# A change to a kernel

A Trainium2 kernel in Tile for eight cores. Each change is traced through the code before it is run; then its result is given, and at the end why.

## The inputs

From the reference program:

~~~python
kernel_name = 'mk_cond_resid_d4_seqx_r4_45e015'
~~~

The reference program's inputs, by name, type and shape, before any split over the cores:

~~~text
x: bfloat16 [2, 1024, 256]
cond_1024: bfloat16 [2, 256]
L0_cond_W_q: bfloat16 [256, 256]
L0_cond_b_q: bfloat16 [256]
L0_cond_W_kv: bfloat16 [256, 512]
L0_cond_b_kv: bfloat16 [512]
L0_cond_no_op_k: bfloat16 [1, 16, 1, 16]
L0_cond_no_op_v: bfloat16 [1, 16, 1, 16]
L0_cond_W_proj: bfloat16 [256, 256]
L0_cond_b_proj: bfloat16 [256]
L1_cond_router_w: bfloat16 [8, 256]
L1_cond_router_t_w: bfloat16 [8, 256]
L1_cond_router_bias: bfloat16 [8]
L1_cond_sw1: bfloat16 [512, 256]
L1_cond_sw3: bfloat16 [512, 256]
L1_cond_sw2: bfloat16 [256, 512]
L1_cond_rw1: bfloat16 [8, 128, 256]
L1_cond_rw2: bfloat16 [8, 256, 128]
L2_cond_weight_matrix: bfloat16 [512, 256]
L2_cond_W_proj: bfloat16 [256, 256]
L2_cond_b_proj: bfloat16 [256]
L3_cond_Wx: bfloat16 [256, 1024]
L3_cond_Wh: bfloat16 [256, 1024]
L3_cond_b: bfloat16 [1024]
~~~

## The kernel

This version passes the check below.

~~~python
import concourse.bass as bass
import concourse.tile as tile
from concourse import mybir
BF = mybir.dt.bfloat16
F32 = mybir.dt.float32
U32 = mybir.dt.uint32
AF = mybir.ActivationFunctionType
OP = mybir.AluOpType
NC = 8
TB = 128
def input_shard_spec():
    return {"x": (None, ("core_a", "core_b", "hbm"), None)}
def prologue(tc, ins, sb, xz, x3t, condT, ident_bf):
    nc = tc.nc
    with tc.sbuf_pool(name="pw", bufs=1) as pw, tc.sbuf_pool(name="pk", bufs=3) as pk, \
            tc.psum_pool(name="pp", bufs=6) as pp, tc.psum_pool(name="pa", bufs=1) as pa:
        def ps(shape, dt=F32):
            return pp.tile(shape, dt, name="ps")
        dq = [nc.sync, nc.scalar]
        nq = [0]
        def load(out, in_):
            dq[nq[0] % 2].dma_start(out=out, in_=in_)
            nq[0] += 1
        def wload(name, key, pat, **kw):
            ap = ins[key].rearrange(pat, **kw)
            t = pw.tile(list(ap.shape), BF, name=name)
            load(t[:], ap)
            return t
        xin = pw.tile([128, 2, 256], BF, name="xin")
        load(xin[:], ins["x"].rearrange("b t d -> t b d"))
        Wq = wload("Wq", "L0_cond_W_q", "(m p) n -> p m n", p=128)
        sw1 = wload("sw1", "L1_cond_sw1", "(a p) d -> p a d", p=128)
        sw3 = wload("sw3", "L1_cond_sw3", "(a p) d -> p a d", p=128)
        rw1 = wload("rw1", "L1_cond_rw1", "e p d -> p e d")
        Wkv = wload("Wkv", "L0_cond_W_kv", "(m p) n -> p m n", p=128)
        Wpr = wload("Wpr", "L0_cond_W_proj", "(m p) n -> p m n", p=128)
        sw2 = wload("sw2", "L1_cond_sw2", "(a p) h -> p a h", p=128)
        rw2 = wload("rw2", "L1_cond_rw2", "e (a p) h -> p e a h", p=128)
        Wm = wload("Wm", "L2_cond_weight_matrix", "(m p) n -> p m n", p=128)
        Wp2 = wload("Wp2", "L2_cond_W_proj", "(m p) n -> p m n", p=128)
        Wx = wload("Wx", "L3_cond_Wx", "(m p) n -> p m n", p=128)
        rtw = wload("rtw", "L1_cond_router_w", "e d -> e d")
        rttw = wload("rttw", "L1_cond_router_t_w", "e d -> e d")
        rows = pw.tile([24, 128], BF, name="rows")
        vecs = [("L0_cond_b_q", 2), ("L0_cond_b_kv", 4), ("L0_cond_b_proj", 2), ("L2_cond_b_proj", 2), ("L3_cond_b", 8)]
        r0 = 0
        col = {}
        for k, n in vecs:
            load(rows[r0:r0 + n, :], ins[k].rearrange("(m p) -> m p", p=128))
            col[k] = r0
            r0 += n
        for k in ("L0_cond_no_op_k", "L0_cond_no_op_v"):
            load(rows[r0:r0 + 2, :], ins[k].rearrange("a (m h) b d -> (a m b) (h d)", m=2))
            col[k] = r0
            r0 += 2
        crow = pw.tile([4, 128], BF, name="crow")
        for m in range(2):
            load(crow[2 * m:2 * m + 2, :], ins["cond_1024"][:, 128 * m:128 * m + 128])
        rb = pw.tile([128, 8], BF, name="rb")
        load(rb[:], ins["L1_cond_router_bias"].unsqueeze(0).partition_broadcast(128) if False else
             ins["L1_cond_router_bias"].rearrange("(o e) -> o e", o=1).to_broadcast([128, 8]))
        ident = pw.tile([128, 128], F32, name="ident")
        nc.gpsimd.memset(ident[:], 1.0)
        nc.gpsimd.affine_select(out=ident[:], in_=ident[:], pattern=[[-1, 128]], compare_op=OP.is_equal, fill=0.0, base=0, channel_multiplier=1)
        nc.vector.tensor_copy(ident_bf[:], ident[:])
        mask = pw.tile([128, 8], F32, name="mask")
        nc.gpsimd.memset(mask[:], 1.0)
        nc.gpsimd.affine_select(out=mask[:], in_=mask[:], pattern=[[-16, 8]], compare_op=OP.is_ge, fill=0.0, base=0, channel_multiplier=1)
        nc.gpsimd.affine_select(out=mask[:], in_=mask[:], pattern=[[16, 8]], compare_op=OP.is_ge, fill=0.0, base=15, channel_multiplier=-1)
        iot = pw.tile([128, 8], F32, name="iot")
        nc.gpsimd.iota(iot[:], pattern=[[1, 8]], base=0, channel_multiplier=0, allow_small_or_imprecise_dtypes=True)
        sel8 = pw.tile([8, 8, 128], BF, name="sel8")
        nc.vector.tensor_copy(sel8[:], ident[0:8, 0:8].unsqueeze(2).to_broadcast([8, 8, 128]))
        ones = pw.tile([1, 128], BF, name="ones")
        nc.vector.memset(ones[:], 1.0)
        ct = ps([128, 64], BF)
        nc.tensor.transpose(ct[:, 0:22], rows[0:22, :], ident_bf[0:22, 0:22])
        nc.tensor.transpose(ct[:, 24:28], crow[:], ident_bf[0:4, 0:4])
        cols = pw.tile([128, 24], F32, name="cols")
        nc.vector.tensor_copy(cols[:, 0:22], ct[:, 0:22])
        nc.vector.tensor_copy(condT[:], ct[:, 24:28].rearrange("p (m b) -> p m b", m=2))
        def c(k, i):
            return cols[:, col[k] + i:col[k] + i + 1]
        xT = pw.tile([128, 2, 256], F32, name="xT")
        xTb = pw.tile([128, 2, 256], BF, name="xTb")
        xp = ps([128, 2, 256], BF)
        for m in range(2):
            for b in range(2):
                nc.tensor.transpose(xp[:, m, 128 * b:128 * b + 128], xin[:, b, 128 * m:128 * m + 128], ident_bf[:])
        nc.vector.tensor_copy(xTb[:], xp[:])
        nc.scalar.copy(xT[:], xp[:])
        kvp = ps([128, 4, 2])
        for j in range(4):
            for m in range(2):
                nc.tensor.matmul(kvp[:, j, :], lhsT=Wkv[:, m, 128 * j:128 * j + 128], rhs=condT[:, m, :], start=(m == 0), stop=(m == 1))
        kvd = pw.tile([128, 4, 2], F32, name="kvd")
        off = pw.tile([128, 4], F32, name="off")
        nc.vector.tensor_sub(off[:, 0:2], cols[:, col["L0_cond_b_kv"]:col["L0_cond_b_kv"] + 2], cols[:, col["L0_cond_no_op_k"]:col["L0_cond_no_op_k"] + 2])
        nc.vector.tensor_sub(off[:, 2:4], cols[:, col["L0_cond_b_kv"] + 2:col["L0_cond_b_kv"] + 4], cols[:, col["L0_cond_no_op_v"]:col["L0_cond_no_op_v"] + 2])
        nc.vector.tensor_tensor(kvd[:], kvp[:], off[:].unsqueeze(2).to_broadcast([128, 4, 2]), OP.add)
        Kd = pw.tile([128, 2, 2, 16], BF, name="Kd")
        Vd = pw.tile([128, 2, 2, 16], BF, name="Vd")
        nc.vector.memset(Kd[:], 0.0)
        nc.vector.memset(Vd[:], 0.0)
        for b in range(2):
            for m in range(2):
                nc.vector.tensor_scalar(Kd[:, b, m, 8 * m:8 * m + 8], mask[:], kvd[:, m, b:b + 1], None, OP.mult)
                nc.vector.tensor_scalar(Vd[:, b, m, 8 * m:8 * m + 8], mask[:], kvd[:, 2 + m, b:b + 1], None, OP.mult)
        v0 = pw.tile([128, 2], BF, name="v0")
        nc.vector.tensor_copy(v0[:], cols[:, col["L0_cond_no_op_v"]:col["L0_cond_no_op_v"] + 2])
        PV = pw.tile([16, 2, 256], BF, name="PV")
        for b in range(2):
            pv = ps([16, 256])
            for m in range(2):
                nc.tensor.matmul(pv[:], lhsT=Vd[:, b, m, :], rhs=Wpr[:, m, :], start=(m == 0), stop=(m == 1))
            nc.vector.tensor_copy(PV[:, b, :], pv[:])
        oc = ps([128, 2])
        for j in range(2):
            for m in range(2):
                nc.tensor.matmul(oc[:, j:j + 1], lhsT=Wpr[:, m, 128 * j:128 * j + 128], rhs=v0[:, m:m + 1], start=(m == 0), stop=(m == 1))
        ocol = pw.tile([128, 2], F32, name="ocol")
        nc.vector.tensor_tensor(ocol[:], oc[:], cols[:, col["L0_cond_b_proj"]:col["L0_cond_b_proj"] + 2], OP.add)
        qT = pw.tile([128, 2, 256], BF, name="qT")
        for j in range(2):
            q = ps([128, 256])
            for m in range(2):
                nc.tensor.matmul(q[:], lhsT=Wq[:, m, 128 * j:128 * j + 128], rhs=xTb[:, m, :], start=(m == 0), stop=(m == 1))
            nc.scalar.activation(qT[:, j, :], q[:], AF.Identity, bias=c("L0_cond_b_q", j))
        w1 = pw.tile([16, 256], BF, name="w1")
        sc = ps([16, 256])
        for b in range(2):
            for m in range(2):
                nc.tensor.matmul(sc[:, 128 * b:128 * b + 128], lhsT=Kd[:, b, m, :], rhs=qT[:, m, 128 * b:128 * b + 128], start=(m == 0), stop=(m == 1))
        nc.scalar.activation(w1[:], sc[:], AF.Sigmoid)
        x1 = pw.tile([128, 2, 256], F32, name="x1")
        x1b = pw.tile([128, 2, 256], BF, name="x1b")
        for j in range(2):
            a = ps([128, 256])
            for b in range(2):
                nc.tensor.matmul(a[:, 128 * b:128 * b + 128], lhsT=PV[:, b, 128 * j:128 * j + 128], rhs=w1[:, 128 * b:128 * b + 128], start=True, stop=True)
            nc.vector.scalar_tensor_tensor(x1[:, j, :], a[:], ocol[:, j:j + 1], xT[:, j, :], OP.add, OP.add)
        nc.vector.tensor_copy(x1b[:], x1[:])
        def transposed(name, blocks):
            n = len(blocks)
            t = pw.tile([128, n, 128], BF, name=name)
            for i0 in range(0, n, 8):
                w = min(8, n - i0)
                p = ps([128, 8, 128], BF)
                for i in range(w):
                    nc.tensor.transpose(p[:, i, :], blocks[i0 + i], ident_bf[:])
                if (i0 // 8) % 2 == 0:
                    nc.vector.tensor_copy(t[:, i0:i0 + w, :], p[:, 0:w, :])
                else:
                    nc.scalar.copy(t[:, i0:i0 + w, :], p[:, 0:w, :])
            return t
        s1T = transposed("s1T", [sw1[:, a, 128 * m:128 * m + 128] for a in range(4) for m in range(2)])
        s3T = transposed("s3T", [sw3[:, a, 128 * m:128 * m + 128] for a in range(4) for m in range(2)])
        r1T = transposed("r1T", [rw1[:, e, 128 * m:128 * m + 128] for e in range(8) for m in range(2)])
        s2T = transposed("s2T", [sw2[:, m, 128 * a:128 * a + 128] for a in range(4) for m in range(2)])
        r2T = transposed("r2T", [rw2[:, e, m, :] for e in range(8) for m in range(2)])
        rp = ps([128, 2, 16], BF)
        for m in range(2):
            nc.tensor.transpose(rp[:, m, 0:8], rtw[:, 128 * m:128 * m + 128], ident_bf[0:8, 0:8])
            nc.tensor.transpose(rp[:, m, 8:16], rttw[:, 128 * m:128 * m + 128], ident_bf[0:8, 0:8])
        rT = pw.tile([128, 2, 8], F32, name="rT")
        rtT = pw.tile([128, 2, 8], BF, name="rtT")
        nc.vector.tensor_copy(rT[:], rp[:, :, 0:8])
        nc.vector.tensor_copy(rtT[:], rp[:, :, 8:16])
        tb = pw.tile([1, 2, 8], F32, name="tb")
        onesf = pw.tile([1, 128], F32, name="onesf")
        nc.vector.memset(onesf[:], 1.0)
        for b in range(2):
            tp = ps([1, 8])
            for m in range(2):
                nc.tensor.matmul(tp[:], lhsT=condT[:, m, b:b + 1], rhs=rtT[:, m, :], start=(m == 0), stop=(m == 1))
            nc.vector.tensor_copy(tb[:, b, :], tp[:])
        combT = pw.tile([8, 256], BF, name="combT")
        for b in range(2):
            lg = ps([128, 8])
            for m in range(2):
                nc.tensor.matmul(lg[:], lhsT=x1[:, m, 128 * b:128 * b + 128], rhs=rT[:, m, :], start=(m == 0), stop=False)
            nc.tensor.matmul(lg[:], lhsT=onesf[:], rhs=tb[:, b, :], start=False, stop=True)
            s = pk.tile([128, 8], F32, name="s")
            nc.scalar.activation(s[:], lg[:], AF.Sigmoid)
            se = pk.tile([128, 8], F32, name="se")
            nc.vector.tensor_add(se[:], s[:], rb[:])
            oh = []
            for i in range(2):
                mx = pk.tile([128, 8], F32, name="mx")
                ix = pk.tile([128, 8], U32, name="ix")
                nc.vector.max(mx[:], se[:])
                nc.vector.max_index(ix[:], mx[:], se[:])
                ixf = pk.tile([128, 1], F32, name="ixf")
                nc.vector.tensor_copy(ixf[:], ix[:, 0:1])
                o = pk.tile([128, 8], F32, name=f"oh{i}")
                nc.vector.tensor_scalar(o[:], iot[:], ixf[:], None, OP.is_equal)
                oh.append(o)
                if i == 0:
                    se2 = pk.tile([128, 8], F32, name="se")
                    nc.vector.scalar_tensor_tensor(se2[:], o[:], -1e30, se[:], OP.mult, OP.add)
                    se = se2
            tk = pk.tile([128, 8], F32, name="tk")
            nc.vector.tensor_add(tk[:], oh[0][:], oh[1][:])
            ssel = pk.tile([128, 8], F32, name="ssel")
            nc.vector.tensor_mul(ssel[:], s[:], tk[:])
            den = pk.tile([128, 4], F32, name="den")
            nc.vector.reduce_sum(den[:, 0:1], ssel[:], mybir.AxisListType.X)
            nc.vector.tensor_scalar(den[:, 1:2], den[:, 0:1], 1e-9, None, OP.add)
            nc.vector.reciprocal(den[:, 2:3], den[:, 1:2])
            nc.vector.tensor_scalar(den[:, 3:4], den[:, 0:1], 1e-9, None, OP.is_gt)
            nc.vector.tensor_mul(den[:, 2:3], den[:, 2:3], den[:, 3:4])
            nc.vector.tensor_scalar(den[:, 3:4], den[:, 3:4], -0.5, 0.5, OP.mult, OP.add)
            g1 = pk.tile([128, 8], F32, name="g1")
            nc.vector.tensor_scalar(g1[:], ssel[:], den[:, 2:3], None, OP.mult)
            comb = pk.tile([128, 8], F32, name="comb")
            nc.vector.scalar_tensor_tensor(comb[:], tk[:], den[:, 3:4], g1[:], OP.mult, OP.add)
            cp = ps([8, 128])
            nc.tensor.transpose(cp[:], comb[:], ident[:])
            nc.vector.tensor_copy(combT[:, 128 * b:128 * b + 128], cp[:])
        hs = pw.tile([128, 4, 256], BF, name="hs")
        for a in range(4):
            u = ps([128, 2, 256])
            for m in range(2):
                nc.tensor.matmul(u[:, 0, :], lhsT=s1T[:, 2 * a + m, :], rhs=x1b[:, m, :], start=(m == 0), stop=(m == 1))
            for m in range(2):
                nc.tensor.matmul(u[:, 1, :], lhsT=s3T[:, 2 * a + m, :], rhs=x1b[:, m, :], start=(m == 0), stop=(m == 1))
            sg = pk.tile([128, 256], F32, name="sg")
            nc.scalar.activation(sg[:], u[:, 0, :], AF.Sigmoid)
            t1 = pk.tile([128, 256], F32, name="t1")
            nc.vector.tensor_mul(t1[:], sg[:], u[:, 0, :])
            nc.vector.tensor_mul(hs[:, a, :], t1[:], u[:, 1, :])
        hr = pw.tile([128, 8, 256], BF, name="hr")
        for e in range(8):
            u = ps([128, 2, 256])
            for m in range(2):
                nc.tensor.matmul(u[:, 0, :], lhsT=r1T[:, 2 * e + m, :], rhs=x1b[:, m, :], start=(m == 0), stop=(m == 1))
            nc.tensor.matmul(u[:, 1, :], lhsT=sel8[:, e, :], rhs=combT[:], start=True, stop=True)
            ge = pk.tile([128, 256], F32, name="ge")
            nc.scalar.activation(ge[:], u[:, 0, :], AF.Gelu)
            nc.vector.tensor_mul(hr[:, e, :], ge[:], u[:, 1, :])
        x2 = pw.tile([128, 2, 256], F32, name="x2")
        x2b = pw.tile([128, 2, 256], BF, name="x2b")
        for j in range(2):
            y = pa.tile([128, 256], F32, name=f"y{j}")
            for a in range(4):
                nc.tensor.matmul(y[:], lhsT=s2T[:, 2 * a + j, :], rhs=hs[:, a, :], start=(a == 0), stop=False)
            for e in range(8):
                nc.tensor.matmul(y[:], lhsT=r2T[:, 2 * e + j, :], rhs=hr[:, e, :], start=False, stop=(e == 7))
            nc.vector.scalar_tensor_tensor(x2[:, j, :], y[:], 1.0 / 3.0, x1[:, j, :], OP.mult, OP.add)
        nc.vector.tensor_copy(x2b[:], x2[:])
        up = ps([128, 2, 2])
        for j in range(2):
            for m in range(2):
                nc.tensor.matmul(up[:, j, :], lhsT=Wp2[:, m, 128 * j:128 * j + 128], rhs=condT[:, m, :], start=(m == 0), stop=(m == 1))
        uT = pw.tile([128, 2, 2], BF, name="uT")
        for j in range(2):
            nc.scalar.activation(uT[:, j, :], up[:, j, :], AF.Gelu, bias=c("L2_cond_b_proj", j))
        cu = ps([128, 2, 2])
        for j in range(2):
            for m in range(2):
                nc.tensor.matmul(cu[:, j, :], lhsT=Wm[:, m, 128 * j:128 * j + 128], rhs=uT[:, m, :], start=(m == 0), stop=(m == 1))
        cuT = pw.tile([128, 2, 2], F32, name="cuT")
        nc.vector.tensor_copy(cuT[:], cu[:])
        x3 = pw.tile([128, 2, 256], F32, name="x3")
        x3b = pw.tile([128, 2, 256], BF, name="x3b")
        for j in range(2):
            y = ps([128, 256])
            for m in range(2):
                nc.tensor.matmul(y[:], lhsT=Wm[:, 2 + m, 128 * j:128 * j + 128], rhs=x2b[:, m, :], start=(m == 0), stop=(m == 1))
            for b in range(2):
                nc.vector.scalar_tensor_tensor(x3[:, j, 128 * b:128 * b + 128], y[:, 128 * b:128 * b + 128], cuT[:, j, b:b + 1], x2[:, j, 128 * b:128 * b + 128], OP.add, OP.add)
        nc.vector.tensor_copy(x3b[:], x3[:])
        order = [1, 0, 3, 2]
        for gi, g in enumerate(order):
            for k in range(2):
                y = ps([128, 256])
                j = 2 * g + k
                for m in range(2):
                    nc.tensor.matmul(y[:], lhsT=Wx[:, m, 128 * j:128 * j + 128], rhs=x3b[:, m, :], start=(m == 0), stop=(m == 1))
                dst = xz[:].rearrange("p (t g k b) -> p g k b t", t=TB, g=4, k=2)[:, gi, k]
                src = y[:].rearrange("p (b t) -> p b t", b=2)
                if k == 0:
                    nc.vector.tensor_scalar(dst, src, c("L3_cond_b", j), None, OP.add)
                else:
                    nc.scalar.activation(dst, src, AF.Identity, bias=c("L3_cond_b", j))
        for b in range(2):
            y = ps([128, 256])
            for j in range(2):
                nc.tensor.transpose(y[:, 128 * j:128 * j + 128], x3[:, j, 128 * b:128 * b + 128], ident[:])
            nc.vector.tensor_copy(x3t[:, 256 * b:256 * b + 256], y[:])
def kernel(tc: tile.TileContext, ins: dict, outs: list) -> None:
    nc = tc.nc
    out = outs[0]
    pid = nc.partition_id()
    with tc.sbuf_pool(name="sb", bufs=1) as sb:
        Wh = sb.tile([128, 2, 1024], BF, name="Wh")
        nc.gpsimd.dma_start(out=Wh[:], in_=ins["L3_cond_Wh"].rearrange("(m p) n -> p m n", p=128))
        ident_bf = sb.tile([128, 128], BF, name="ident_bf")
        condT = sb.tile([128, 2, 2], BF, name="condT")
        xz = sb.tile([128, TB * 16], BF, name="xz")
        x3t = sb.tile([128, 512], F32, name="x3t")
        exz = sb.tile([128, NC, TB * 16], BF, name="exz")
        ex3 = sb.tile([128, NC, 512], F32, name="ex3")
        prologue(tc, ins, sb, xz, x3t, condT, ident_bf)
        with tc.collective(replica_groups=[list(range(NC))], shared_outs=[exz[:], ex3[:]], sems=1) as cc:
            (recv,) = cc.sems
            n = cc.remote_dma_broadcast_einops(exz[:], xz[:], remote_sem=recv, repeat="R p f -> S p R f")
            n += cc.remote_dma_broadcast_einops(ex3[:], x3t[:], remote_sem=recv, repeat="R p f -> S p R f")
            cc.wait_inc(recv, n, acquire=[exz[:], ex3[:]])
        with tc.If(pid == 0):
            lstm(tc, out, Wh, ident_bf, condT, xz, x3t, exz, ex3)
def lstm(tc, out, Wh, ident_bf, condT, xz, x3t, exz, ex3):
    nc = tc.nc
    gate_cols = [256, 0, 768, 512]
    with tc.sbuf_pool(name="lk", bufs=2) as lk, tc.sbuf_pool(name="l1", bufs=1) as l1, \
            tc.psum_pool(name="lp", bufs=1) as lp:
        d0s = []
        for i in range(2):
            d = l1.tile([128, 8], F32, name=f"d0_{i}")
            nc.vector.memset(d[:], 0.0)
            d0s.append(d)
        C = lk.tile([128, 4], F32, name="C")
        nc.vector.memset(C[:], 0.0)
        h = condT
        with tc.manual_schedule():
            for r in range(NC):
                blk = lk.tile([128, TB, 2, 2], BF, name="blk")
                zsrc = xz[:] if r == 0 else exz[:, r, :]
                for t in range(TB):
                    P = [lp.tile([128, 4], F32, name=f"p{g}") for g in range(4)]
                    for g in range(4):
                        o = 16 * t + 4 * g
                        nc.tensor.matmul(P[g][:], lhsT=ident_bf[:], rhs=zsrc[:, o:o + 4], start=True, stop=False, skip_group_check=True)
                    for g in range(4):
                        for m in range(2):
                            for k in range(2):
                                c0 = gate_cols[g] + 128 * k
                                nc.tensor.matmul(P[g][:, 2 * k:2 * k + 2], lhsT=Wh[:, m, c0:c0 + 128], rhs=h[:, m, :], start=False, stop=(m == 1), skip_group_check=True)
                    F = lk.tile([128, 4], F32, name="F")
                    O = lk.tile([128, 4], F32, name="O")
                    d0 = d0s[t % 2]
                    d1 = lp.tile([128, 8], F32, name="d1")
                    nc.scalar.activation(F[:], P[0][:], AF.Sigmoid)
                    nc.scalar.activation(d0[:, 1:8:2], P[1][:], AF.Sigmoid)
                    nc.scalar.activation(d1[:, 0:8:2], P[2][:], AF.Tanh)
                    nc.vector.tensor_mul(d1[:, 1:8:2], F[:], C[:])
                    nc.scalar.activation(O[:], P[3][:], AF.Sigmoid)
                    Cp = lp.tile([128, 8], F32, name="Cp")
                    nc.vector.tensor_tensor_scan(Cp[:], d0[:], d1[:], 0.0, OP.mult, OP.add)
                    Tp = lp.tile([128, 4], F32, name="Tp")
                    nc.scalar.activation(Tp[:], Cp[:, 1:8:2], AF.Tanh)
                    C = lk.tile([128, 4], F32, name="C")
                    nc.vector.tensor_copy(C[:], Cp[:, 1:8:2])
                    nc.vector.tensor_mul(blk[:, t].rearrange("p m b -> p (m b)"), O[:], Tp[:])
                    h = blk[:, t]
                x3s = x3t[:] if r == 0 else ex3[:, r, :]
                for b in range(2):
                    op = lp.tile([128, 256], BF, name="op")
                    for m in range(2):
                        nc.tensor.transpose(op[:, 128 * m:128 * m + 128], blk[:, :, m, b], ident_bf[:])
                    ot = lk.tile([128, 256], BF, name="ot")
                    nc.vector.tensor_tensor(ot[:], x3s[:, 256 * b:256 * b + 256], op[:], OP.add)
                    nc.sync.dma_start(out=out[b, TB * r:TB * r + TB, :], in_=ot[:])
~~~

## The check

Each version is built for the chip and then run in the instruction-level simulator with its race detector on. The run must end, and the outputs must be finite and agree with the reference within bounds. A version can fail by a data race, a semaphore race, a deadlock, NaN or inf, wrong values, a read of memory that it has not written, or a refusal by the build. The simulator fills memory that was never written with NaN and refuses most reads of bytes that still belong to an earlier tile. Tile gives a tile its slot at its first write; tiles of one tag take their slots in the order in which the code first writes them, while other ready work may be reordered; a deadlock over slots is found when the kernel is built.

## Change 1, to the kernel above

~~~diff
--- before.py
+++ after.py
@@ -312,52 +312,87 @@
 def lstm(tc, out, Wh, ident_bf, condT, xz, x3t, exz, ex3):
     nc = tc.nc
     gate_cols = [256, 0, 768, 512]
-    with tc.sbuf_pool(name="lk", bufs=2) as lk, tc.sbuf_pool(name="l1", bufs=1) as l1, \
-            tc.psum_pool(name="lp", bufs=1) as lp:
-        d0s = []
-        for i in range(2):
-            d = l1.tile([128, 8], F32, name=f"d0_{i}")
-            nc.vector.memset(d[:], 0.0)
-            d0s.append(d)
-        C = lk.tile([128, 4], F32, name="C")
-        nc.vector.memset(C[:], 0.0)
-        h = condT
-        with tc.manual_schedule():
-            for r in range(NC):
-                blk = lk.tile([128, TB, 2, 2], BF, name="blk")
-                zsrc = xz[:] if r == 0 else exz[:, r, :]
-                for t in range(TB):
-                    P = [lp.tile([128, 4], F32, name=f"p{g}") for g in range(4)]
+    GE = "sem-ge"
+    with tc.sbuf_pool(name="l1", bufs=1) as l1, tc.psum_pool(name="lp", bufs=1) as lp:
+        hist = l1.tile([128, NC * TB, 2, 2], BF, name="hist")
+        Is = [l1.tile([128, 8], F32, name=f"ia{i}") for i in range(2)]
+        Os = [l1.tile([128, 4], F32, name=f"os{i}") for i in range(2)]
+        Cs = l1.tile([128, 4], F32, name="Cs")
+        big = l1.tile([128, 512], BF, name="big")
+        ots = [l1.tile([128, 256], BF, name=f"ot{i}") for i in range(4)]
+        P = [lp.tile([128, 512], F32, name=f"p{g}") for g in range(4)]
+        zg = lp.tile([128, 8], F32, name="zg")
+        Cp = lp.tile([128, 8], F32, name="Cp")
+        FT = lp.tile([128, 8], F32, name="FT")
+        op = lp.tile([128, 256], BF, name="op")
+        nc.vector.memset(zg[:], 0.0)
+        nc.vector.memset(Cp[:], 0.0)
+        nc.vector.memset(Cs[:], 0.0)
+        nc.vector.memset(big[:], 0.0)
+        for r in range(NC):
+            zsrc = xz[:] if r == 0 else exz[:, r, :]
+            sP, sA, sD, sX, sY, sO, sQ = [tc.alloc_semaphore(f"{n}{r}") for n in "PADXYOQ"]
+            dn = {}
+            with tc.tile_critical(done=dn):
+                def xz_mm(t):
                     for g in range(4):
                         o = 16 * t + 4 * g
-                        nc.tensor.matmul(P[g][:], lhsT=ident_bf[:], rhs=zsrc[:, o:o + 4], start=True, stop=False, skip_group_check=True)
+                        mm = nc.tensor.matmul(P[g][:, 0:4], lhsT=ident_bf[:], rhs=zsrc[:, o:o + 4], start=True, stop=False, skip_group_check=True)
+                        if t:
+                            mm.wait_op(sA, 3 * (t - 1) + 2, GE)
+                xz_mm(0)
+                for t in range(TB):
+                    T = r * TB + t
+                    h = condT if T == 0 else hist[:, T - 1]
                     for g in range(4):
                         for m in range(2):
                             for k in range(2):
                                 c0 = gate_cols[g] + 128 * k
-                                nc.tensor.matmul(P[g][:, 2 * k:2 * k + 2], lhsT=Wh[:, m, c0:c0 + 128], rhs=h[:, m, :], start=False, stop=(m == 1), skip_group_check=True)
-                    F = lk.tile([128, 4], F32, name="F")
-                    O = lk.tile([128, 4], F32, name="O")
-                    d0 = d0s[t % 2]
-                    d1 = lp.tile([128, 8], F32, name="d1")
-                    nc.scalar.activation(F[:], P[0][:], AF.Sigmoid)
-                    nc.scalar.activation(d0[:, 1:8:2], P[1][:], AF.Sigmoid)
-                    nc.scalar.activation(d1[:, 0:8:2], P[2][:], AF.Tanh)
-                    nc.vector.tensor_mul(d1[:, 1:8:2], F[:], C[:])
-                    nc.scalar.activation(O[:], P[3][:], AF.Sigmoid)
-                    Cp = lp.tile([128, 8], F32, name="Cp")
-                    nc.vector.tensor_tensor_scan(Cp[:], d0[:], d1[:], 0.0, OP.mult, OP.add)
-                    Tp = lp.tile([128, 4], F32, name="Tp")
-                    nc.scalar.activation(Tp[:], Cp[:, 1:8:2], AF.Tanh)
-                    C = lk.tile([128, 4], F32, name="C")
-                    nc.vector.tensor_copy(C[:], Cp[:, 1:8:2])
-                    nc.vector.tensor_mul(blk[:, t].rearrange("p m b -> p (m b)"), O[:], Tp[:])
-                    h = blk[:, t]
-                x3s = x3t[:] if r == 0 else ex3[:, r, :]
+                                mm = nc.tensor.matmul(P[g][:, 2 * k:2 * k + 2], lhsT=Wh[:, m, c0:c0 + 128], rhs=h[:, m, :], start=False, stop=(m == 1), skip_group_check=True)
+                                if t and g == 0 and m == 0 and k == 0:
+                                    mm.wait_op(sD, 2 * t, GE)
+                        mm.then_inc(sP, 1)
+                    ob = {4: 0, 6: 1}.get(t) if r else None
+                    if ob is None:
+                        for _ in range(3):
+                            nc.tensor.matmul(P[0][:, 4:512], lhsT=ident_bf[:], rhs=big[:, 4:512], start=True, stop=True, skip_group_check=True).wait_op(sY, 2 * t + 1, GE)
+                    else:
+                        if ob:
+                            nc.tensor.wait_ge(sQ, 1)
+                        for m in range(2):
+                            tr = nc.tensor.transpose(op[:, 128 * m:128 * m + 128], hist[:, T - t - TB:T - t, m, ob], ident_bf[:])
+                        tr.then_inc(sO, 1)
+                    if t + 1 < TB:
+                        xz_mm(t + 1)
+                    ia, os = Is[t % 2], Os[t % 2]
+                    nc.scalar.activation(FT[:, 0:4], P[0][:, 0:4], AF.Sigmoid).wait_op(sP, 4 * t + 1, GE).then_inc(sY, 1)
+                    nc.scalar.activation(ia[:, 0:8:2], P[1][:, 0:4], AF.Sigmoid).wait_op(sP, 4 * t + 2, GE).then_inc(sA, 1)
+                    nc.scalar.activation(zg[:, 1:8:2], P[2][:, 0:4], AF.Tanh).wait_op(sP, 4 * t + 3, GE).then_inc(sX, 1)
+                    nc.scalar.activation(os[:], P[3][:, 0:4], AF.Sigmoid).wait_op(sP, 4 * t + 4, GE).then_inc(sA, 1)
+                    nc.scalar.activation(FT[:, 4:8], Cp[:, 1:8:2], AF.Tanh).wait_op(sD, 2 * t + 1, GE).then_inc(sA, 1)
+                    nc.vector.tensor_mul(ia[:, 1:8:2], FT[:, 0:4], Cs[:]).wait_op(sY, 2 * t + 1, GE).then_inc(sX, 1)
+                    nc.vector.tensor_tensor_scan(Cp[:], zg[:], ia[:], 0.0, OP.mult, OP.add).wait_op(sX, 2 * t + 2, GE).then_inc(sD, 1)
+                    nc.vector.tensor_mul(hist[:, T].rearrange("p m b -> p (m b)"), os[:], FT[:, 4:8]).wait_op(sA, 3 * t + 3, GE).then_inc(sD, 1)
+                    nc.vector.tensor_copy(Cs[:], Cp[:, 1:8:2]).wait_op(sD, 2 * t + 1, GE).then_inc(sY, 1)
+                    if ob is not None:
+                        x3s = x3t[:] if r == 1 else ex3[:, r - 1, :]
+                        nc.vector.tensor_tensor(ots[2 * (r % 2) + ob][:], x3s[:, 256 * ob:256 * ob + 256], op[:], OP.add).wait_op(sO, ob + 1, GE).then_inc(sQ, 1)
+                dn[(sP, 4 * TB)] = [p[:] for p in P] + [ident_bf[:], Wh[:], big[:]] + ([condT[:], xz[:]] if r == 0 else [exz[:]])
+                dn[(sD, 2 * TB)] = [hist[:], Cp[:], FT[:], zg[:], Is[0][:], Is[1][:], Os[0][:], Os[1][:]]
+                dn[(sY, 2 * TB)] = [Cs[:]]
+                dn[(sA, 3 * TB)] = []
+                dn[(sX, 2 * TB)] = []
+                if r:
+                    dn[(sO, 2)] = []
+                    dn[(sQ, 2)] = [op[:], (x3t if r == 1 else ex3)[:], ots[2 * (r % 2)][:], ots[2 * (r % 2) + 1][:]]
+            if r:
                 for b in range(2):
-                    op = lp.tile([128, 256], BF, name="op")
-                    for m in range(2):
-                        nc.tensor.transpose(op[:, 128 * m:128 * m + 128], blk[:, :, m, b], ident_bf[:])
-                    ot = lk.tile([128, 256], BF, name="ot")
-                    nc.vector.tensor_tensor(ot[:], x3s[:, 256 * b:256 * b + 256], op[:], OP.add)
-                    nc.sync.dma_start(out=out[b, TB * r:TB * r + TB, :], in_=ot[:])
+                    nc.sync.dma_start(out=out[b, TB * (r - 1):TB * r, :], in_=ots[2 * (r % 2) + b][:])
+        r = NC - 1
+        ol = l1.tile([128, 2, 256], BF, name="ol")
+        for b in range(2):
+            pt = P[b][:, 0:128].bitcast(BF)
+            for m in range(2):
+                nc.tensor.transpose(pt[:, 128 * m:128 * m + 128], hist[:, r * TB:, m, b], ident_bf[:])
+            nc.vector.tensor_tensor(ol[:, b, :], ex3[:, r, 256 * b:256 * b + 256], pt, OP.add)
+            nc.sync.dma_start(out=out[b, TB * r:, :], in_=ol[:, b, :])
~~~

### Trace

1. The diff is one hunk over `lstm`.
- Pools: `lk` goes. SBUF `l1` gains `hist` [128,1024,2,2] bf16, `Is`, `Os`, `Cs`, `big`, four `ots`, `ol`. PSUM `lp` holds four `P` of [128,512] fp32, `zg`, `Cp`, `FT`, `op`.
- Memsets of `zg`, `Cp`, `Cs`, `big` to zero.
- `manual_schedule` becomes one `tile_critical` per r, with seven semaphores sP, sA, sD, sX, sY, sO, sQ per r.
- `xz_mm(t+1)` is issued at the end of step t and waits on sA.
- Three filler matmuls into `P[0][:, 4:512]` with `start=True`.
- Scan operands swap: `zg` (PSUM) first, `ia` (SBUF) second.
- Output of block r-1 is formed at t=4 and t=6 of block r; the last block goes through `P[b]` bitcast after the loop.

2. Space. PSUM: 4 P + `zg` + `Cp` + `FT` + `op` = 8 banks, exactly the total; the prologue pools are closed. `hist` is 8 KiB per partition; SBUF is far from the limit. Semaphores: 56 new.

3. Increments per step t.
- sP: `mm.then_inc(sP, 1)` once per g, values 4t+1..4t+4.
- sA: sigmoid `ia` 3t+1, sigmoid `os` 3t+2, tanh of `Cp` 3t+3.
- sD: scan 2t+1, `hist` multiply 2t+2.
- sY: sigmoid `FT[:, 0:4]` on ScalarE, and `Cs` copy on VectorE.
- sX: tanh `zg` on ScalarE, and the `ia` multiply on VectorE.
Finals 512, 384, 256, 256, 256 match `dn`.

4. sY has two incrementing engines. Can the wrong pair meet `sY >= 2t+1`? At t=0 only the F sigmoid can give 1, because the `Cs` copy waits sD 1, the scan, which follows the multiply that waits sY 1. At t=1 the value 3 needs F(0), copy(0), F(1). Copy(1) waits on scan(1), which follows multiply(1) itself, so it cannot fill the count for the multiply. For the filler matmuls, copy(t) also lies causally behind F(t), so the count implies F(t). One loose point: F(1) can fire before copy(0), since F(1) depends only on `hist` multiply(0). No wait uses an even sY value inside the block, so the order of those two does not matter.

5. sX: the scan waits 2t+2, which needs tanh(t) and multiply(t). Tanh(t+1) needs sP 4(t+1)+3, behind sD 2t+2, behind scan(t). Closed.

6. Scan arithmetic. `zg` = [0, g, 0, g...], `ia` = [i, f·C, ...]. State = zg·state + ia: even element gives i, odd gives g·i + f·C. That equals the old cell update. Even columns of `zg` come from the memset; both halves of `ia` are written each step. Only one tensor input is in PSUM in each VectorE instruction: `zg`, `FT`, `Cp`, `op`, `pt`.

7. Written-bits in `P[0]`. TensorE order in step t: Wh matmuls, fillers, `xz_mm(t+1)`, Wh matmuls of t+1. The filler's `start=True` clears the bank's bits, then `xz_mm` starts again on columns 0:4 and sets them, and the Wh matmuls accumulate. The Trainium skill, TensorE page, states matmuls complete in program order. The filler waits sY 2t+1, so F(t) has left the bank. Correct.

8. `xz_mm(t+1)` waits `3*t + 2`, the `os` sigmoid of step t, the last of the four gate reads in the ScalarE queue. At t=0: sA 2; at t=126: 380. The count covers `ia` and `os` directly; F and the `zg` tanh precede `os` on the same FIFO queue. At t=4 and 6 with r>0 there is no filler, and this wait alone guards `P[0]`.

9. Bank `FT`. The Trainium skill, PSUM page, says two engines on one bank and quadrant collide even on disjoint columns. ScalarE writes `FT[:, 0:4]`, VectorE reads it after sY 2t+1. ScalarE writes `FT[:, 4:8]` after sD 2t+1, the scan, which waited sX 2t+2 and so the multiply. VectorE reads `FT[:, 4:8]` after sA 3t+3. F(t+1) waits sP 4t+5, whose group began with the wait on sD 2t+2. Every pair is chained.

10. Bank `Cp`. Scan writes. ScalarE tanh reads after sD 2t+1. The VectorE copy's own wait is also sD 2t+1, which alone would let both read the bank together. The copy stands behind the `hist` multiply in the VectorE FIFO, and that multiply waits sA 3t+3, the tanh's completion. So the copy starts after the tanh has ended. Scan(t+1) overwrites `Cp` after multiply(t+1), which waited sY 2t+3, including copy(t). The same count orders the write of `Cs` before its read.

11. Bank `zg`: tanh(t+1) lies behind sD 2t+2, after scan(t). `ia` and `os` alternate, and their rewrites at t+2 lie behind the same chain. The scan's read of `ia[:, 0:8:2]` relies on sX including the tanh, which follows the `ia` sigmoid on ScalarE's FIFO; this is a transitive edge through queue order.

12. `h = hist[:, T-1]`: for t>0 the first Wh matmul waits sD 2t, multiply(t-1). The weight operand is `Wh`, constant, so early weight loading is harmless. For t=0, r>0, the previous section released `hist` at sD 256.

13. Output path, r=1: t=4, `hist[:, 0:128, m, 0]` transposed into `op`, sO 1; add waits sO 1, sQ 1. At t=6 TensorE waits sQ 1 before overwriting `op`; add waits sO 2. The transposes' weight operand comes from the finished previous block. `ots` index 2(r%2)+ob; DMA goes to rows 0:128. r=7 writes rows 768:896 from `ex3[:, 6]`. Tail writes rows 896:1024 from `ex3[:, 7]`; `pt` is [128,256] bf16, aligned pairs. All rows covered.

14. r=0 touches neither `op` nor `ots`, and `dn` omits them. First writes of `hist`, `P`, `FT`, `Is`, `Os`, `ots` occur inside critical sections; how `tile_critical` handles `done` is not printed. `ident_bf` is also read by transposes at t≤6, complete before sP 512.

15. Deadlock, trip t=0: xz, Wh matmuls, F, multiply, tanh, scan, tanh, multiply, copy. Fillers wait only on F(t) and copy(t-1), neither of which needs a later TensorE instruction. No cycle.

16. Weighing. No certain fault appears. The riskiest access is the VectorE copy out of bank `Cp` beside ScalarE's tanh, closed by `.wait_op(sA, 3 * t + 3, GE)` on the preceding multiply. Next come the two-engine semaphores sY and sX, whose waited values are met by one set only. A pass is forecast, with a residual chance of a race report on the queue-order edges.

Verdict before the run: it passes the check (chance of passing: 62 in 100).

### Result

The version failed with a data race.

~~~text
concourse.bass_interp.WorkerRaceCondition: Worker process crashed during simulation: 1 (exit code 1)
Worker 1 raised bass_rust.PsumBankConflict: PSUM bank conflict (core 0): PE WRITE(p1_675) and the earlier Activation READ(p1_675) both use PSUM bank 1, partitions 0-31, and nothing orders them: the earlier instruction is Activation instruction #675 and engine PE is only synchronized with Activation instructions through #674. Two engines may not access one 2048-byte PSUM bank within the same 32-partition quadrant at the same time, reads included and whether or not their bytes overlap (here partitions 0-127 on Activation and 0-127 on PE): the bank is one single-ported RAM per partition and the h [cut]
Prior Instruction I-4776 : ACT Activation wait:S[P0]>=510 out=[dt.float32@ia1_665_set:[[8, 128], [2, 4]]] in=[dt.float32@p1_675_set:[[512, 128], [1, 4]], 0, 1, 0] func=ActivationFunctionType.Sigmoid  update:S[A0]++1 layer=timed_kernel
Current Instruction I-4792 :  PE Matmult out=[dt.float32@p1_675_set:[[512, 128], [1, 4]]] in=[dt.bfloat16@exz_110_set+2052:[[16384, 128], [1, 4]], dt.bfloat16@ident_bf_106_set:[[128, 128], [1, 128]]] start_tensor_calc=True stop_tensor_calc=False tile_size=(128, 128) tile_position=(0, 0)  layer=timed_kernel
Prior Instruction Traceback:
File "kernel.py", line 311, in kernel
lstm(tc, out, Wh, ident_bf, condT, xz, x3t, exz, ex3)
File "kernel.py", line 369, in lstm
nc.scalar.activation(ia[:, 0:8:2], P[1][:, 0:4], AF.Sigmoid).wait_op(sP, 4 * t + 2, GE).then_inc(sA, 1)
~~~

## Trying a fix

The Activation read waits for 510, which is `4 * t + 2` at t=127: the last sigmoid of `P[1]` in block r=0. The PE write reads `exz` at offset 2052, that is r=1, t=0, g=1: the second matmul of `xz_mm(0)`, which has no wait of its own because of `if t:`. Change 1 releases every P tile at `dn[(sP, 4 * TB)]`. Count 512 is reached when the last Wh matmul ends, before ScalarE's gate reads at t=127. A filler's wait on sY 255 orders PE only after the F sigmoid, #674. P must be released at sA 384: that last tanh follows all four reads in ScalarE's queue, and `os` waited for sP 512. Moving the entry cures all blocks and the tail. `Cp` has the same slip: the `Cs` copy reads it after sD 256, so its release belongs at sY 256.

~~~diff
--- before.py
+++ after.py
@@ -378,8 +378,8 @@
                         x3s = x3t[:] if r == 1 else ex3[:, r - 1, :]
                         nc.vector.tensor_tensor(ots[2 * (r % 2) + ob][:], x3s[:, 256 * ob:256 * ob + 256], op[:], OP.add).wait_op(sO, ob + 1, GE).then_inc(sQ, 1)
-                dn[(sP, 4 * TB)] = [p[:] for p in P] + [ident_bf[:], Wh[:], big[:]] + ([condT[:], xz[:]] if r == 0 else [exz[:]])
-                dn[(sD, 2 * TB)] = [hist[:], Cp[:], FT[:], zg[:], Is[0][:], Is[1][:], Os[0][:], Os[1][:]]
-                dn[(sY, 2 * TB)] = [Cs[:]]
-                dn[(sA, 3 * TB)] = []
+                dn[(sP, 4 * TB)] = [ident_bf[:], Wh[:], big[:]] + ([condT[:], xz[:]] if r == 0 else [exz[:]])
+                dn[(sD, 2 * TB)] = [hist[:], FT[:], zg[:], Is[0][:], Is[1][:], Os[0][:], Os[1][:]]
+                dn[(sY, 2 * TB)] = [Cs[:], Cp[:]]
+                dn[(sA, 3 * TB)] = [p[:] for p in P]
                 dn[(sX, 2 * TB)] = []
                 if r:
~~~

The next block's first write of each P bank, and the tail's transposes, now wait for sA 384, after all gate reads. That count needs only the old block's own work, so no cycle arises, and no space or total changes. The fillers at t=127 may still run after sA 384, but every next writer of `P[0]` is TensorE, behind them in its queue. The remaining risk is a hidden fault at a later block boundary or in the output path. Chance of passing: 72 in 100.

The patched version passed the check.

The pass confirms that with the four changed entries no reported race, deadlock or wrong value remains; the patched version was not run on a chip. It cures the fault and keeps the critical sections. The next `xz_mm(0)` now waits also for the last scan and the last tanh, which is more than the fault needs: the try's "must be released at sA 384" is too strict, since sA 383, the last `os` sigmoid, already follows the four gate reads. The move of `Cp` was not tested alone, and the message shows no fault there: the next access to `Cp` is the next block's scan, which stands behind that block's first multiply, and that multiply reads `Cs` and so waits for sY 256, the `Cs` copy's own increment. The try's "before ScalarE's gate reads at t=127" is too wide: only `os` waits for 512, while the other three wait for 509, 510 and 511 and may already be running or done.

## Why change 1 failed

Before the change Tile tracked each access to the P tiles itself. In the changed version the `done` map speaks for a whole section, so a count listed there has to follow every access, reads included, that nothing else orders before the next section's conflicting use. The fillers at t=127 may end after sA 384, and that is safe because TensorE's queue keeps them ahead of the next writes of `P[0]`.

The rule broken is that of the Trainium skill, PSUM page: two engines must not use one bank and quadrant unordered. A collision raises an error and colliding readers mostly get wrong data, so a chip is exposed too; how often depends on timing.

The trace in hindsight. Step 8 checked `xz_mm(t+1)` for t=0 to 126 and never visited `xz_mm(0)`. Step 3 said "Finals 512, 384, 256, 256, 256 match `dn`": the counts are right, but no step matched each listed buffer to its last accessor. Step 14 set the matter aside with "how `tile_critical` handles `done` is not printed", although step 12 had relied on that meaning ("released `hist` at sD 256"). The same reading, applied to `P`, would have shown the gap beside an empty `dn[(sA, 3 * TB)] = []`. Step 14 also left out the fillers at t=127, which read `ident_bf` and `big` after the last increment of sP; this does no harm, because nothing writes either tile afterwards.

Step 10 ordered the `Cs` copy inside a block but did not compare it with the release of `Cp`. Step 16 named the wrong riskiest access, and its "No certain fault appears" is false.

To carry over. When hand-synchronised loops are split into consecutive critical sections, check each buffer in the `done` map against its last access on each engine, readers included, accept an access later than the count only where TensorE's queue (for two TensorE instructions, different row tiles apart), another wait or an explicit drain orders it before the next conflicting use, and trace the first instruction of the next section, where `if t:` guards drop the in-loop waits.
